# A change to a kernel

A Trainium2 kernel in raw Bass. Each change is traced through the code before it is run; then its result is given, and at the end why.

## The inputs

From the reference program:

~~~python
kernel_name = 'mk_macaron_d1_jaxref_r8_14dc1d'
~~~

The reference program's inputs, by name, type and shape:

~~~text
L0_attn_x: float32 [8, 256, 128]
L0_attn_WQ: float32 [128, 128]
L0_attn_bQ: float32 [128]
L0_attn_WK: float32 [128, 128]
L0_attn_bK: float32 [128]
L0_attn_WV: float32 [128, 128]
L0_attn_bV: float32 [128]
L0_attn_WO: float32 [8, 128]
L0_attn_bO: float32 [128]
L0_ffn_W_exp: float32 [128, 512]
L0_ffn_b_exp: float32 [512]
L0_ffn_up_weights: float32 [9, 256, 2, 2]
L0_ffn_up_bias: float32 [512]
L0_ffn_down_weights: float32 [9, 256, 2, 2]
L0_ffn_W_con: float32 [512, 128]
L0_ffn_b_con: float32 [128]
L0_ffn_down_bias: float32 [128]
~~~

## The kernel

This version passes the check below. Parts that the changes do not touch are left out, as marked.

~~~python
import concourse.bass as bass
from concourse import mybir
from contextlib import ExitStack
F32 = mybir.dt.float32
BF16 = mybir.dt.bfloat16
ALU = mybir.AluOpType
ACT = mybir.ActivationFunctionType
AX = mybir.AxisListType
B, S, D, H = 8, 256, 128, 16
DH = D // H
HID = 4 * D
C = HID // D
STAGES = HID.bit_length() - 1
EPS = 1e-5
SCALE = float(DH) ** -0.5
MASKED = -1e30
HH = H // 2
HP = HH // 2
J = S // 64
UNITS = 2 * B
PARTS = 3
ROWS = PARTS * PARTS * DH
VW = 32
MAX_AT = {3: 0, 0: 256, 2: 320}
EXP_AT = {3: 0, 0: 64, 1: 320}
def build(nc, x, WQ, bQ, WK, bK, WV, bV, WO, bO, W_exp, b_exp, up_w, up_b, down_w, W_con, b_con, down_b, out):
    ctx = ExitStack()
    with ctx:
        def sb(name, shape, dt=F32):
            return ctx.enter_context(nc.sbuf_tensor(name, shape, dt))
        def sem(name):
            return ctx.enter_context(nc.semaphore(name))
        X = sb("X", [128, B, 2, D])
        HT = sb("HT", [128, B, C, S])
        XNT = sb("XNT", [128, B, S])
        XN = sb("XN", [128, 2, 2, D])
        XN2T = sb("XN2T", [128, S])
        YS = sb("YS", [128, S])
        ST1 = sb("ST1", [128, 2 * B, 6])
        ST = sb("ST", [128, 2, 6])
        VE = sb("VE", [128, 2])
        MV1 = sb("MV1", [128, B, 2, 2])
        RS1 = sb("RS1", [128, B, 2])
        MV = sb("MV", [128, 2, 2])
        RS = sb("RS", [128, 2])
        POW = sb("POW", [128, B * 2])
        WUP = sb("WUP", [128, 2, HID])
        WDT = sb("WDT", [128, 2, HID])
        TM = sb("TM", [128, 2, HID])
        WDN = sb("WDN", [128, C, D])
        BW = sb("BW", [128, STAGES, 1024])
        PR = BW[:, :, :].rearrange("p s n -> p (s n)").bitcast(BF16)[:, 0:B * 2 * PARTS * S]\
            .rearrange("p (b q i t) -> p b q i t", b=B, q=2, i=PARTS)
        WQs = sb("WQs", [128, D])
        WKs = sb("WKs", [128, D])
        WVs = sb("WVs", [128, D])
        WQP = sb("WQP", [128, D])
        WKP = sb("WKP", [128, D])
        WOs = sb("WOs", [DH + 1, D])
        BV = sb("BV", [128, D])
        BVP = sb("BVP", [128, D // 2])
        ROW = sb("ROW", [C, 2, D])
        RTM = sb("RTM", [C, 2, D])
        RW = sb("RW", [C, STAGES - 2, 256])
        RCOL = sb("RCOL", [8, D])
        COL = sb("COL", [128, 12])
        CW = sb("CW", [128, 2, 2, 4])
        CT = sb("CT", [128, 3, C])
        BUP = sb("BUP", [128, C])
        BQS = sb("BQS", [128, 1])
        BY = sb("BY", [128, 2])
        IDF = sb("IDF", [128, 128])
        IDB = sb("IDB", [128, 128], BF16)
        TRI = sb("TRI", [128, 2, 128])
        MSK = sb("MSK", [128, 2, 4, 64], BF16)
        QKF = sb("QKF", [128, 2, 2, S])
        RES = sb("RES", [128, 2, 2, S])
        QS = sb("QS", [128, 4, HH, S], BF16)
        KS = sb("KS", [128, 4, HH, S], BF16)
        VA = sb("VA", [128, B, 2 * D])
        OWN = sb("OWN", [128, 2])
        VS = sb("VS", [128, 2, H // 2, J, VW])
        PX = HT[:, 0:5, :, :].rearrange("p b c t -> p (b c t)")\
            .rearrange("p (g k n) -> p g k n", g=2, k=5)
        ONES = sb("ONES", [128, 2], BF16)
        PM = sb("PM", [128, 2, 5, 8])
        NM = sb("NM", [128, HP, J])
        NR = sb("NR", [128, HP * J])
        MP = sb("MP", [128, 8, HP * J], BF16)
        ZC = sb("ZC", [128, HP * J])
        EPSC = sb("EPSC", [128, 2])
        HOLD = sb("HOLD", [128, 1])
        HOLDP = sb("HOLDP", [128, 1])
        MT = sb("MT", [PARTS * HP * J, 128], BF16)
        OT = sb("OT", [128, S])
        RD = sb("RD", [128, 2 * HH])
        ZH = sb("ZH", [128, 2, DH, H])
        Z = sb("Z", [128, 2, DH])
        ZT = sb("ZT", [DH + 1, S])
        P = [ctx.enter_context(nc.psum_tensor(f"P{i}", [128, 512], F32)) for i in range(8)]
        scr_q = nc.dram_tensor("scr_q", [B, ROWS + PARTS, H, S], BF16).ap()
        scr_k = nc.dram_tensor("scr_k", [B, PARTS * DH, H, S], BF16).ap()
        x_in = [sem(f"x_in{i}") for i in range(2)]
        w_in = sem("w_in")
        wup_in = sem("wup_in")
        wcon_in = sem("wcon_in")
        rcol_in = sem("rcol_in")
        cw_in = sem("cw_in")
        own_ready = sem("own_ready")
        vs_ready = sem("vs_ready")
        wqk_ready = sem("wqk_ready")
        idb_ready = sem("idb_ready")
        dn_stage = sem("dn_stage")
        col_t = sem("col_t")
        xc1_ready = sem("xc1_ready")
        rs1_ready = sem("rs1_ready")
        ve2_ready = sem("ve2_ready")
        ve3_ready = sem("ve3_ready")
        upw_in = [sem(f"upw_in{s}") for s in range(STAGES)]
        dnw_in = [sem(f"dnw_in{s}") for s in range(STAGES)]
        row_in = sem("row_in")
        const = sem("const")
        id_ready = sem("id_ready")
        tri_ready = sem("tri_ready")
        msk_ready = sem("msk_ready")
        dve_chain = sem("dve_chain")
        pool_chain = sem("pool_chain")
        ln1_stats = sem("ln1_stats")
        up_stage = sem("up_stage")
        wc_t = sem("wc_t")
        wdt_ready = sem("wdt_ready")
        wdn_t = sem("wdn_t")
        wdn_ready = sem("wdn_ready")
        row_folded = sem("row_folded")
        col_ready = sem("col_ready")
        bias_ready = sem("bias_ready")
        xn1_ready = sem("xn1_ready")
        t1_done = sem("t1_done")
        xnt1_ready = sem("xnt1_ready")
        up1_done = [sem(f"up1_done{c}") for c in range(C)]
# ... lines 141 to 161 left out
        zeros_out = sem("zeros_out")
        fills = sem("fills")
        stack_in = [sem(f"stack_in{u}") for u in range(4)]
        s1_done = [sem(f"s1_done{k}") for k in range(5)]
# ... lines 166 to 187 left out
        mv3_ready = sem("mv3_ready")
        rs3_ready = sem("rs3_ready")
        xn3_ready = sem("xn3_ready")
        t3_done = sem("t3_done")
        xnt3_ready = sem("xnt3_ready")
        up3_done = [sem(f"up3_done{c}") for c in range(C)]
        gelu3_done = [sem(f"gelu3_done{c}") for c in range(C)]
        down3_done = sem("down3_done")
        ys3_ready = sem("ys3_ready")
        yt3_done = sem("yt3_done")
        out_ready = sem("out_ready")
        out_sent = sem("out_sent")
        CONSTS = 6
        up_flat = up_w.rearrange("s k a c -> s (k a c)")
        down_flat = down_w.rearrange("s k a c -> s (k a c)")
        FIRST, LAST = 0, UNITS + 2
        LOOP_FROM, ROUNDS = 5, 2
        def steps(eng, step):
            for s in range(FIRST, LOOP_FROM):
                step(s, s, 0)
            with eng.Fori(0, ROUNDS) as it:
                for s in range(LOOP_FROM, LOOP_FROM + 4):
                    step(s, it * 4 + s, it)
            for s in range(LOOP_FROM + 4 * ROUNDS, LAST + 1):
                step(s, s, 0)
        def batches(eng, step, last=None):
            step(0, 0)
            step(1, 1)
            with eng.Fori(0, B // 2 - 2) as it:
                step(it * 2 + 2, 2)
                step(it * 2 + 3, 3)
            step(B - 2, B - 2)
            if last:
                last()
            else:
                step(B - 1, B - 1)
        def one(b):
            return bass.ds(b, 1)
        def xb(b):
            return X[:, one(b), :, :].rearrange("p o u d -> p (o u) d")
        def part(b, i):
            return PR[:, one(b), :, i, :].rearrange("p o q t -> p (o q) t")
        def max_in(eng, g, t):
            eng.wait_ge(mts_ready, t + 1)
            for par in range(2):
                eng.dma_start(QS[ROWS:ROWS + PARTS, g % 4, HP * par:HP * (par + 1), :]
                              .rearrange("i h t -> i (h t)"),
                              MT[:, 64 * par:64 * par + 64]).then_inc(m_in[g % 4], 16)
        def bank(g, k):
            return (5 * g + k) % 2
        def max_bank(g, k):
            return bank(g, k) + (2 if g < 2 else 0)
        def head(par, hp):
            return HP * par + hp
        block = ctx.enter_context(nc.Block())
        @block.sync
        def _(sp):
            def load_x(n):
                half = slice(n * B // 2, (n + 1) * B // 2)
                sp.dma_start(X[:, half, :, :].rearrange("p b u d -> p (b u) d"),
                             x[half].rearrange("b (u p) d -> p (b u) d", p=128)).then_inc(x_in[n], 16)
            load_x(0)
            sp.dma_start(WUP[:, 0, :], W_exp).then_inc(wup_in, 16)
            for s in range(STAGES):
                sp.dma_start(BW[:, s, :], up_flat[s].partition_broadcast(128)).then_inc(upw_in[s], 16)
                if s == 3:
                    load_x(1)
            for n in range(STAGES):
                sp.wait_ge(up_stage, n + 1)
                sp.dma_start(BW[:, n, :], down_flat[STAGES - 1 - n].partition_broadcast(128))\
                  .then_inc(dnw_in[n], 16)
                if n == 3:
                    for w, of in ((WQs[:, :], WQ), (WKs[:, :], WK), (WVs[:, :], WV), (WOs[0:DH, :], WO),
                                  (WOs[DH:DH + 1, :], bO.rearrange("(o n) -> o n", o=1)),
                                  (BV[:, :], bV.partition_broadcast(128))):
                        sp.dma_start(w, of).then_inc(w_in, 16)
            sp.wait_ge(fills, 2)
            sp.dma_start(scr_q[:, ROWS:ROWS + PARTS, :, :].rearrange("b r h t -> r b (h t)"),
                         QS[ROWS:ROWS + PARTS, 0:2, :, :].rearrange("r u h t -> r (u h t)").unsqueeze(1)
                         .to_broadcast([PARTS, B, H * S])).then_inc(zeros_out, 16)
            def load_unit(u, b, half):
                heads = slice(half * HH, (half + 1) * HH)
                sp.dma_start(QS[0:ROWS + PARTS, u, :, :].rearrange("p h t -> p (h t)"),
                             scr_q[one(b), :, heads, :].rearrange("o r h t -> (o r) (h t)"))\
                  .then_inc(stack_in[u], 16)
                src = scr_k[one(b), :, heads, :].rearrange("o r h t -> o r (h t)")
                sp.dma_start(KS[0:ROWS, u, :, :].rearrange("p h t -> p (h t)"),
                             src.to_broadcast([PARTS, PARTS * DH, HH * S])).then_inc(stack_in[u], 16)
            def parts_out(b, done):
                sp.wait_ge(part3_done, b + 1)
                for j in range(PARTS):
                    dst = scr_q[one(b), 0:ROWS, :, :].rearrange("o (i j d) h t -> j (o d h) i t", i=PARTS, j=PARTS)[j]
                    sp.dma_start(dst, PR[:, one(b), 0, :, :].rearrange("p o i t -> p (o i) t")).then_inc(done, 16)
                sp.dma_start(scr_k[one(b)].rearrange("o (j d) h t -> (o d h) j t", j=PARTS),
                             PR[:, one(b), 1, :, :].rearrange("p o i t -> p (o i) t")).then_inc(done, 16)
            for b in range(2):
                parts_out(b, scr_out[b])
# ... lines 285 to 306 left out
            with sp.Fori(0, B) as b:
                sp.wait_ge(out_ready, b + 1)
                sp.dma_start(out[one(b)].rearrange("o (u p) d -> p (o u) d", p=128), xb(b))\
                  .then_inc(out_sent, 16)
            sp.wait_ge(out_sent, 16 * B)
        @block.gpsimd
        def _(pool):
            chain = [0]
            def link(ins):
                chain[0] += 1
                ins.then_inc(pool_chain, 1)
                pool.wait_ge(pool_chain, chain[0])
            link(pool.memset(IDF[:, :], 0.0))
            pool.affine_select(out=IDF[:, :], in_=IDF[:, :], compare_op=ALU.not_equal, fill=1.0, base=0,
                               pattern=[[-1, 128]], channel_multiplier=1).then_inc(id_ready, 1)
            pool.memset(ONES[:, :], 1.0).then_inc(const, 1)
            pool.memset(ZC[:, :], 0.0).then_inc(const, 1)
            pool.memset(MP[:, :, :], 0.0).then_inc(const, 1)
            pool.memset(ZT[:, :], float(H)).then_inc(const, 1)
            pool.memset(POW[:, :], -0.5).then_inc(const, 1)
            pool.memset(EPSC[:, :], EPS).then_inc(const, 1)
            link(pool.memset(TRI[:, :, :], 0.0))
            pool.affine_select(out=TRI[:, 0, :], in_=TRI[:, 0, :], compare_op=ALU.is_ge, fill=MASKED,
                               base=0, pattern=[[-1, 128]], channel_multiplier=1).then_inc(tri_ready, 1)
            pool.affine_select(out=TRI[:, 1, :], in_=TRI[:, 1, :], compare_op=ALU.is_ge, fill=MASKED,
                               base=0, pattern=[[1, 128]], channel_multiplier=-1).then_inc(tri_ready, 1)
            pool.wait_ge(row_in, 32)
            for s in range(STAGES - 2):
                w = 2 ** s
                y = ROW[:, s % 2, :].rearrange("p (n a w) -> p n a w", a=2, w=w)
                W = RW[:, s, :].rearrange("p (n w a c) -> p n w a c", w=w, a=2, c=2)
                for i in range(2):
                    ins = pool.tensor_tensor(RTM[:, i, :].rearrange("p (n a w) -> p n a w", a=2, w=w),
                                             W[:, :, :, :, i].rearrange("p n w a -> p n a w"),
                                             y[:, :, i:i + 1, :].to_broadcast([C, D // (2 * w), 2, w]), ALU.mult)
                link(ins)
                ins = pool.tensor_tensor(ROW[:, (s + 1) % 2, :], RTM[:, 0, :], RTM[:, 1, :], ALU.add)
                if s < STAGES - 3:
                    link(ins)
            ins.then_inc(row_folded, 1)
            def rstd1(n):
                half = slice(n * B // 2, (n + 1) * B // 2)
                pool.wait_ge(ln1_stats, n + 1)
                link(pool.tensor_scalar(MV1[:, half, :, 1], MV1[:, half, :, 1], EPS, None, ALU.add))
                link(pool.tensor_tensor(RS1[:, half, :].rearrange("p b u -> p (b u)"),
                                        MV1[:, half, :, 1].rearrange("p b u -> p (b u)"), POW[:, 0:B], ALU.pow))
            def xn1(b, n):
                if n >= 2:
                    pool.wait_ge(t1_done, b - 1)
                xn = XN[:, n % 2, :, :]
                pool.tensor_tensor(xn, xb(b), MV1[:, one(b), :, 0:1].rearrange("p o u c -> p (o u) c")
                                   .to_broadcast([128, 2, D]), ALU.subtract).then_inc(xc1_ready, 1)
                pool.wait_ge(xc1_ready, b + 1)
                pool.tensor_tensor(xn, xn, RS1[:, one(b), :].rearrange("p o u -> p (o u)").unsqueeze(2)
                                   .to_broadcast([128, 2, D]), ALU.mult).then_inc(xn1_ready, 1)
            rstd1(0)
            pool.wait_ge(col_ready, 1)
            pool.wait_ge(cw_in, 32)
            for i in range(2):
                ins = pool.tensor_tensor(
                    CT[:, i, :].rearrange("p (n a) -> p n a", a=2), CW[:, 0, :, :]
                    .rearrange("p n (a c) -> p n a c", c=2)[:, :, :, i],
                    COL[:, 0:C].rearrange("p (n c) -> p n c", c=2)[:, :, i:i + 1].to_broadcast([128, 2, 2]), ALU.mult)
            link(ins)
            link(pool.tensor_tensor(CT[:, 2, :], CT[:, 0, :], CT[:, 1, :], ALU.add))
            for i in range(2):
                ins = pool.tensor_tensor(
                    CT[:, i, :].rearrange("p (a n) -> p n a", a=2), CW[:, 1, :, :]
                    .rearrange("p n (a c) -> p n a c", c=2)[:, :, :, i],
                    CT[:, 2, :].rearrange("p (c n) -> p n c", c=2)[:, :, i:i + 1].to_broadcast([128, 2, 2]), ALU.mult)
            link(ins)
            link(pool.tensor_tensor(CT[:, 2, :], CT[:, 0, :], CT[:, 1, :], ALU.add))
            pool.tensor_tensor(BUP[:, :], CT[:, 2, :], COL[:, 4:8], ALU.add).then_inc(bias_ready, 1)
            pool.tensor_scalar(BQS[:, :], COL[:, 8:9], SCALE, None, ALU.mult).then_inc(bias_ready, 1)
            link(pool.tensor_tensor(BY[:, 0:1], COL[:, 10:11], COL[:, 11:12], ALU.add))
            pool.tensor_scalar(BY[:, 1:2], BY[:, 0:1], 0.5, None, ALU.mult).then_inc(bias_ready, 1)
            xn1(0, 0)
            xn1(1, 1)
            with pool.Fori(1, B // 4) as it:
                xn1(it * 2, 2)
                xn1(it * 2 + 1, 3)
            rstd1(1)
            with pool.Fori(B // 4, B // 2) as it:
                xn1(it * 2, 2)
                xn1(it * 2 + 1, 3)
            link(pool.memset(VS[:, :, :, :, :], 0.0))
            for par in range(2):
                at = VW // 2 * par + DH
                ins = pool.memset(VS[64 * par:64 * par + 64, :, :, :, at:at + 1]
                                  .rearrange("p b a j w -> p (b a j) w"), 1.0)
            link(ins)
            def rstd2(b):
                pool.wait_ge(mv2_ready, b + 1)
                pool.tensor_tensor(VE[:, :], MV[:, :, 1], EPSC[:, :], ALU.add).then_inc(ve2_ready, 1)
                pool.wait_ge(ve2_ready, b + 1)
                pool.tensor_tensor(RS[:, :], VE[:, :], POW[:, 0:2], ALU.pow).then_inc(rs2_ready, 1)
            def split_max(g, t):
                nm = NM[:, :, :].rearrange("p a j -> p (a j)")
                pool.wait_ge(nm_ready, t + 1)
                if g >= 1:
                    pool.wait_ge(mt_done, t)
                pool.tensor_tensor(MP[:, 0, :], nm, ZC[:, :], ALU.add).then_inc(mp1, 1)
                pool.wait_ge(mp1, t + 1)
                pool.tensor_tensor(NR[:, :], nm, MP[:, 0, :], ALU.subtract).then_inc(mp2, 1)
                pool.wait_ge(mp2, t + 1)
                pool.tensor_tensor(MP[:, 1, :], NR[:, :], ZC[:, :], ALU.add).then_inc(mp3, 1)
                pool.wait_ge(mp3, t + 1)
                pool.tensor_tensor(MP[:, 2, :], NR[:, :], MP[:, 1, :], ALU.subtract).then_inc(mp_ready, 1)
            def half2(b, n):
                if n + 2 < B:
                    rstd2(b + 2)
                if n == B - 1:
                    split_max(0, 0)
                    split_max(1, 1)
                pool.wait_ge(part1_done, b + 1)
                if n >= 2:
                    pool.wait_ge(part3_done, b - 1)
                pool.tensor_tensor(RES[:, n % 2, :, :], QKF[:, n % 2, :, :], part(b, 0), ALU.subtract)\
                    .then_inc(res_ready, 1)
            rstd2(0)
            rstd2(1)
            batches(pool, half2)
            def rstd3(b):
                pool.wait_ge(mv3_ready, b + 1)
                pool.tensor_tensor(VE[:, :], MV[:, :, 1], EPSC[:, :], ALU.add).then_inc(ve3_ready, 1)
                pool.wait_ge(ve3_ready, b + 1)
                pool.tensor_tensor(RS[:, :], VE[:, :], POW[:, 0:2], ALU.pow).then_inc(rs3_ready, 1)
            def step(s, t, it):
                b = s // 2
# ... lines 436 to 439 left out
                if s % 2 == 0 and 0 <= b < B:
                    if b >= 2:
                        pool.wait_ge(pv_done, t - 2)
                    pool.tensor_tensor(HOLDP[:, :], ZC[:, 0:1], ZC[:, 0:1], ALU.add)
                    n = H // 2 * J
                    pool.tensor_tensor(VS[:, b % 2, :, :, :].rearrange("p a j (c w) -> p (a j) c w", c=2)[:, :, :, 0:DH],
                                       VA[:, one(2 * it + b), :].rearrange("p o (n d) -> p (o n) d", d=DH)
                                       .unsqueeze(2).to_broadcast([128, n, 2, DH]),
                                       OWN[:, :].unsqueeze(1).unsqueeze(3).to_broadcast([128, n, 2, DH]),
                                       ALU.mult).then_inc(vs_ready, 1)
            pool.wait_ge(vb_ready, B)
            pool.wait_ge(own_ready, 2)
            steps(pool, step)
        @block.scalar
        def _(act):
            act.dma_start(ROW[:, 0, :], b_exp.rearrange("(c n) -> c n", c=C)).then_inc(row_in, 16)
            act.dma_start(RW[:, :, :], up_flat[0:STAGES - 2].rearrange("s (c n) -> c s n", c=C))\
                .then_inc(row_in, 16)
            act.dma_start(WDN[:, :, :], W_con.rearrange("(c p) e -> p c e", p=128)).then_inc(wcon_in, 16)
            act.dma_start(RCOL[0:C, :], up_b.rearrange("(c n) -> c n", c=C)).then_inc(rcol_in, 16)
            for n, v in ((4, bQ), (5, bK)):
                act.dma_start(RCOL[n:n + 1, :].rearrange("o (d h) -> o d h", h=H),
                              v.rearrange("(o h d) -> o d h", o=1, h=H),
                               allow_slow_non_contiguous=True).then_inc(rcol_in, 16)
            for n, v in ((6, b_con), (7, down_b)):
                act.dma_start(RCOL[n:n + 1, :], v.rearrange("(o n) -> o n", o=1)).then_inc(rcol_in, 16)
            for m in range(2):
                act.dma_start(CW[:, m, :, :], up_w[STAGES - 2 + m].rearrange("(n p) a c -> p n (a c)", p=128))\
                    .then_inc(cw_in, 16)
            act.wait_ge(const, CONSTS)
            for dst, of in ((KS, ONES[:, :].bitcast(F32)), (QS, ZC[:, 0:1])):
                dst = dst[:, :, :, :].rearrange("p u h t -> p (u h t)").bitcast(F32)
                act.activation(dst, of.to_broadcast([128, 4 * HH * S // 2]), ACT.Copy).then_inc(fills, 1)
            act.wait_ge(wc_t, 1)
            act.activation(WDT[:, 0, :], P[7][:, :], ACT.Copy).then_inc(wdt_ready, 1)
            act.wait_ge(col_t, 1)
            act.activation(COL[:, 0:12], P[6][:, 0:12], ACT.Copy).then_inc(col_ready, 1)
            act.activation(IDB[:, :], IDF[:, :], ACT.Copy).then_inc(idb_ready, 1)
            act.wait_ge(tri_ready, 2)
            for par in range(2):
                rows = slice(64 * par, 64 * par + 64)
                for m in range(2):
                    act.activation(MSK[rows, m, :, :], TRI[rows, m, 64 * par:64 * par + 64].unsqueeze(1)
                                   .to_broadcast([64, 4, 64]), ACT.Copy).then_inc(msk_ready, 1)
            def gelu(b, c, ps, up_done, gelu_done):
                act.wait_ge(up_done[c], b + 1)
                act.activation(HT[:, one(b), c, :].rearrange("p o t -> p (o t)"), ps[:, 0:S],
                               ACT.Gelu, bias=BUP[:, c:c + 1]).then_inc(gelu_done[c], 1)
            def xnt(b, ps, t_done, ready):
                act.wait_ge(t_done, b + 1)
                act.activation(XNT[:, one(b), :].rearrange("p o t -> p (o t)"), ps[:, 0:S], ACT.Copy)\
                   .then_inc(ready, 1)
            def ys(b, ps, down_done, ready):
                act.wait_ge(down_done, b + 1)
                act.activation(YS[:, :], ps[:, 0:S], ACT.Identity, bias=BY[:, 1:2], scale=0.5)\
                   .then_inc(ready, 1)
            xnt(0, P[0], t1_done, xnt1_ready)
            act.wait_ge(bias_ready, 3)
            xnt(1, P[0], t1_done, xnt1_ready)
            def gelus1(b, n):
                gelu(b, 0, P[1], up1_done, gelu1_done)
                gelu(b, 1, P[2], up1_done, gelu1_done)
                if n + 2 < B:
                    xnt(b + 2, P[0], t1_done, xnt1_ready)
                gelu(b, 2, P[3], up1_done, gelu1_done)
                gelu(b, 3, P[4], up1_done, gelu1_done)
# ... lines 506 to 510 left out
            act.wait_ge(w_in, 16 * 6)
            for dst, w in ((WQP, WQs), (WKP, WKs)):
                act.activation(dst[:, :].rearrange("k (d h) -> k d h", h=H),
                               w[:, :].rearrange("k (h d) -> k d h", h=H), ACT.Copy).then_inc(wqk_ready, 1)
            def ys1(b, first=False):
                if not first:
                    act.wait_ge(yt1_done, b)
                ys(b, P[5], down1_done, ys1_ready)
            def xn2t(b, first=False):
                if not first:
                    act.wait_ge(v_done, b)
                act.wait_ge(t2_done, b + 1)
                act.activation(XN2T[:, :], P[0][:, 0:S], ACT.Copy).then_inc(xn2t_ready, 1)
            def qk(b, n):
                if n >= 2:
                    act.wait_ge(res_ready, b - 1)
                if n == 0:
                    act.wait_ge(dn_stage, STAGES)
                act.wait_ge(qk_done, b + 1)
                for m, (bias, scale) in enumerate(((BQS[:, :], SCALE), (COL[:, 9:10], 1.0))):
                    for dst in (QKF[:, n % 2, m, :], part(b, 0)[:, m, :]):
                        ins = act.activation(dst, P[7][:, m * S:(m + 1) * S], ACT.Identity,
                                             bias=bias, scale=scale)
                ins.then_inc(part1_done, 1)
            def max_t(t):
                act.wait_ge(mt_done, t + 1)
                act.activation(MT[:, :], P[5][0:PARTS * HP * J, 0:64].bitcast(BF16), ACT.Copy)\
                   .then_inc(mts_ready, 1)
            def half2(b, n):
                xn2t(b, n == 0)
                if n + 2 < B:
                    ys1(b + 2)
                qk(b, n)
# ... lines 544 to 548 left out
            def exps(g, k, t):
                act.wait_ge(s2_done[k], t)
                act.activation(PX[:, g % 2, k, :], P[2 + bank(g, k)][:, :], ACT.Exp).then_inc(exp_done[k], 1)
            def ffn2(b, n):
                for c in range(C):
                    gelu(b, c, P[c], up3_done, gelu3_done)
                if n >= 1:
                    ys3(b - 1, n == 1)
                if n == 2:
                    xnt(B - 1, P[5][:, S:2 * S], t3_done, xnt3_ready)
            def ys3(b, first=False, ps=P[4]):
                if not first:
                    act.wait_ge(yt3_done, b)
                ys(b, ps, down3_done, ys3_ready)
            def step(s, t, it):
                def ex(k):
                    if 0 <= s < UNITS:
                        exps(s, k, t + 1)
# ... lines 567 to 579 left out
                if s % 2 and 0 <= b < B:
                    act.wait_ge(zt_done, 2 * it + (b + 1))
                    if b >= 1:
                        act.wait_ge(wo_done, 2 * it + b)
                    act.activation(ZT[0:DH, :], P[7][0:DH, 0:S], ACT.Copy).then_inc(zts_ready, 1)
                if s == UNITS:
                    ffn2(0, 0)
                if 0 <= s - 1 < UNITS:
                    act.wait_ge(pv_done, t)
                    if s >= 2:
                        act.wait_ge(ott_done, t - 1)
                    act.activation(OT[:, :], P[4][:, 0:S], ACT.Copy).then_inc(ot_ready, 1)
                ex(4)
                if s > UNITS:
                    ffn2(s - UNITS, s - UNITS)
            steps(act, step)
            with act.Fori(3, B - 1) as b:
                ffn2(b, 3)
            ffn2(B - 1, B - 1)
            ys3(B - 1, ps=P[7])
        @block.vector
        def _(dve):
            chain = [0]
            def link(ins):
                chain[0] += 1
                ins.then_inc(dve_chain, 1)
                dve.wait_ge(dve_chain, chain[0])
            def stats1(half):
                dve.wait_ge(x_in[half], 16)
                tiles = range(half * B, half * B + B)
                for n in tiles:
                    ins = dve.bn_stats(ST1[:, n, :], X[:, n // 2, n % 2, :])
                link(ins)
                for n in tiles:
                    ins = dve.bn_aggr(MV1[:, n // 2, n % 2, :], ST1[:, n, :])
                ins.then_inc(ln1_stats, 1)
            link(dve.memset(OWN[:, :], 0.0))
            for par in range(2):
                dve.memset(OWN[64 * par:64 * par + 64, par:par + 1], 1.0).then_inc(own_ready, 1)
            stats1(0)
            def stage(W, y, o, w, transposed, done):
                yv = y.rearrange("p (n a w) -> p n a w", a=2, w=w)
                Wv = W.rearrange("p (n w a c) -> p n w a c", w=w, a=2, c=2)
                for i in range(2):
                    wv = Wv[:, :, :, :, i].rearrange("p n w a -> p n a w") if not transposed else \
                        Wv[:, :, :, i, :].rearrange("p n w a -> p n a w")
                    ins = dve.tensor_tensor(TM[:, i, :].rearrange("p (n a w) -> p n a w", a=2, w=w), wv,
                                            yv[:, :, i:i + 1, :].to_broadcast([128, HID // (2 * w), 2, w]), ALU.mult)
                link(ins)
                ins = dve.tensor_tensor(o, TM[:, 0, :], TM[:, 1, :], ALU.add)
                done(ins)
            dve.wait_ge(wup_in, 16)
            for s in range(STAGES):
                dve.wait_ge(upw_in[s], 16)
                def done(ins):
                    ins.then_inc(up_stage, 1)
                    dve.wait_ge(up_stage, s + 1)
                stage(BW[:, s, :], WUP[:, s % 2, :], WUP[:, (s + 1) % 2, :], 2 ** s, False, done)
            stats1(1)
            dve.wait_ge(wdt_ready, 1)
            for n in range(STAGES):
                dve.wait_ge(dnw_in[n], 16)
                def done(ins):
                    ins.then_inc(dn_stage, 1)
                    dve.wait_ge(dn_stage, n + 1)
                stage(BW[:, n, :], WDT[:, n % 2, :], WDT[:, (n + 1) % 2, :], 2 ** (STAGES - 1 - n), True, done)
            dve.wait_ge(wdn_t, 1)
            dve.tensor_copy(WDN[:, :, :].rearrange("p c e -> p (c e)"), P[7][:, :]).then_inc(wdn_ready, 1)
            dve.wait_ge(w_in, 16 * 6)
            def stats(b, st_done, mv_done):
                for u in range(2):
                    ins = dve.bn_stats(ST[:, u, :], X[:, one(b), u, :].rearrange("p o d -> p (o d)"))
                ins.then_inc(st_done, 1)
                dve.wait_ge(st_done, b + 1)
                dve.memset(HOLD[:, :], 0.0)
                for u in range(2):
                    ins = dve.bn_aggr(MV[:, u, :], ST[:, u, :])
                ins.then_inc(mv_done, 1)
            def normalise(b, n, rs_ready, left, ready):
                if n >= 2:
                    dve.wait_ge(left, b - 1)
                dve.wait_ge(rs_ready, b + 1)
                for u in range(2):
                    ins = dve.tensor_scalar(XN[:, n % 2, u, :], X[:, one(b), u, :].rearrange("p o d -> p (o d)"),
                                            MV[:, u, 0:1], RS[:, u:u + 1], ALU.subtract, ALU.mult)
                ins.then_inc(ready, 1)
            def x1_stats(b):
                dve.wait_ge(yt1_done, b + 1)
                dve.tensor_tensor(xb(b), xb(b), P[6][:, 0:S].rearrange("p (u d) -> p u d", u=2), ALU.add)\
                   .then_inc(x1_done, 1)
                dve.wait_ge(x1_done, b + 1)
                dve.memset(HOLD[:, :], 0.0)
                stats(b, st2, mv2_ready)
            def v_blocks(b):
                dve.wait_ge(v_done, b + 1)
                dve.tensor_tensor(VA[:, one(b), :].rearrange("p o (a j d) -> p (o a) j d", j=J, d=DH),
                                  P[1][:, 0:S].rearrange("p (j a d) -> p a j d", j=J, d=DH),
                                  BVP[:, :].rearrange("p (a d) -> p a d", d=DH).unsqueeze(2)
                                  .to_broadcast([128, H // 2, J, DH]), ALU.add).then_inc(vb_ready, 1)
            def parts(b, n):
                dve.wait_ge(res_ready, b + 1)
                dve.tensor_copy(part(b, 1), RES[:, n % 2, :, :]).then_inc(part2_done, 1)
                dve.wait_ge(part2_done, b + 1)
                dve.tensor_tensor(part(b, 2), RES[:, n % 2, :, :], part(b, 1), ALU.subtract)\
                   .then_inc(part3_done, 1)
            for par in range(2):
                rows = slice(64 * par, 64 * par + 64)
                ins = dve.tensor_copy(
                    BVP[rows, :].rearrange("p (f n) -> p f n", f=2),
                    BV[rows, :].rearrange("p (f c n) -> p f c n", f=2, c=2)[:, :, par, :])
            link(ins)
            def maxima(g, k, t):
                dve.wait_ge(s1_done[k], t)
                dve.tensor_reduce(PM[:, g % 2, k, :], P[max_bank(g, k)][:, :].rearrange("p (n w) -> p n w", w=64),
                                  AX.X, ALU.max).then_inc(max_done[k], 1)
            def neg_max(g, t):
                if g >= 1:
                    dve.wait_ge(mp2, t)
                dve.wait_ge(max_done[4], t + 1)
                pm = PM[:, g % 2, :, :]
                for j, of in ((3, pm[:, 0:HP, 0:4]), (0, pm[:, 0:HP, 4:5]), (2, pm[:, 0:HP, 5:8]),
                              (1, pm[:, HP, :].rearrange("p (a j) -> p a j", j=2))):
                    ins = dve.tensor_reduce(NM[:, :, j], of, AX.X, ALU.max, negate=True)
                ins.then_inc(nm_ready, 1)
            def norm2(b, n):
                normalise(b, n, rs2_ready, t2_done, xn2_ready)
            def half2(b, n):
                v_blocks(b)
                if n + 2 < B:
                    x1_stats(b + 2)
                if 1 <= n < B - 2:
                    parts(b - 1, n - 1)
                if n + 2 < B:
                    norm2(b + 2, n + 2)
            def first_maxima():
                for k in range(5):
                    maxima(0, k, 1)
                neg_max(0, 0)
                maxima(1, 0, 2)
                maxima(1, 1, 2)
                v_blocks(B - 1)
                for k in range(2, 5):
                    maxima(1, k, 2)
                neg_max(1, 1)
                parts(B - 3, B - 3)
# ... lines 725 to 728 left out
            def stats3(b):
                dve.wait_ge(x2_done, b + 1)
                dve.memset(HOLD[:, :], 0.0)
                stats(b, st3, mv3_ready)
            def result(b):
                dve.wait_ge(yt3_done, b + 1)
                dve.tensor_tensor(xb(b), xb(b), P[6][:, 0:S].rearrange("p (u d) -> p u d", u=2), ALU.add)\
                   .then_inc(out_ready, 1)
            def step(s, t, it):
                def mx(k):
                    if 0 <= s + 2 < UNITS:
                        maxima(s + 2, k, t + 3)
                mx(0)
                b = (s - 4) // 2
                if s % 2 == 0 and 0 <= b < B:
                    dve.wait_ge(wo_done, 2 * it + (b + 1))
                    x = xb(2 * it + b)
                    dve.tensor_tensor(x, x, P[7][:, S:2 * S].rearrange("p (u d) -> p u d", u=2), ALU.add)\
                       .then_inc(x2_done, 1)
                if s < 2:
# ... lines 749 to 755 left out
                if 0 <= g < UNITS:
# ... lines 757 to 759 left out
                    dve.wait_ge(rd_ready, t - 1)
                    at = HH * (g % 2)
                    dve.tensor_tensor(ZH[:, :, :, at:at + HH].rearrange("p u d h -> p u h d"),
                                      P[6][:, 0:2 * 128].rearrange("p (u h w) -> p u h w", u=2, w=VW // 2)[:, :, :, 0:DH],
                                      RD[:, :].rearrange("p (u h) -> p u h", u=2).unsqueeze(3)
                                      .to_broadcast([128, 2, HH, DH]), ALU.mult).then_inc(zh_ready, 1)
                    if g % 2:
                        dve.wait_ge(zh_ready, t - 1)
                        if g >= 2:
                            dve.wait_ge(zt_done, 2 * it + g // 2)
                        dve.tensor_reduce(Z[:, :, :].rearrange("p u d -> p (u d)"),
                                          ZH[:, :, :, :].rearrange("p u d h -> p (u d) h"),
                                          AX.X, ALU.add).then_inc(z_ready, 1)
                mx(3)
                mx(4)
# ... lines 775 to 785 left out
        def _(pe):
# ... lines 787 to 792 left out
            pe.wait_ge(row_folded, 1)
            pe.transpose(P[6][:, 0:C], ROW[:, (STAGES - 2) % 2, :], IDF[0:C, 0:C])
            pe.transpose(P[6][:, C:C + 8], RCOL[:, :], IDF[0:8, 0:8]).then_inc(col_t, 1)
            def t_x(b, ps, ready, left, done, first, slot):
                pe.wait_ge(ready, b + 1)
                if not first:
                    pe.wait_ge(left, b)
                for u in range(2):
                    ins = pe.transpose(ps[:, u * 128:(u + 1) * 128], XN[:, slot, u, :], IDF[:, :])
                ins.then_inc(done, 1)
            def up(b, c, ps, ready, gelu_done, done, first=False):
                if c == 0:
                    pe.wait_ge(ready, b + 1)
                if not first:
                    pe.wait_ge(gelu_done[c], b)
                pe.matmul(ps[:, 0:S], WUP[:, STAGES % 2, c * 128:(c + 1) * 128],
                          XNT[:, one(b), :].rearrange("p o t -> p (o t)"), start=True, stop=True)\
                  .then_inc(done[c], 1)
            def down(b, ps, gelu_done, ys_ready, done, first=False):
                if not first:
                    pe.wait_ge(ys_ready, b)
                for c in range(C):
                    pe.wait_ge(gelu_done[c], b + 1)
                    ins = pe.matmul(ps[:, 0:S], WDN[:, c, :],
                                    HT[:, one(b), c, :].rearrange("p o t -> p (o t)"),
                                    start=c == 0, stop=c == C - 1)
                ins.then_inc(done, 1)
            def t_y(b, ys_ready, left, done, first=False):
                pe.wait_ge(ys_ready, b + 1)
                if not first:
                    pe.wait_ge(left, b)
                for u in range(2):
                    ins = pe.transpose(P[6][:, u * 128:(u + 1) * 128], YS[:, u * 128:(u + 1) * 128], IDF[:, :])
                ins.then_inc(done, 1)
            def up1(b, c, first=False):
                up(b, c, P[1 + c], xnt1_ready, gelu1_done, up1_done, first)
            def t_x1(b, n):
                t_x(b, P[0], xn1_ready, xnt1_ready, t1_done, n == 0, n % 2)
            def half1(b, n):
                up1(b, 0, n == 0)
                up1(b, 1, n == 0)
                if n + 2 < B:
                    t_x1(b + 2, n + 2)
                up1(b, 2, n == 0)
                up1(b, 3, n == 0)
            t_x1(0, 0)
            t_x1(1, 1)
            pe.wait_ge(up_stage, STAGES)
            batches(pe, half1)
            pe.wait_ge(dn_stage, STAGES)
            for c in range(C):
                ins = pe.transpose(P[7][:, c * 128:(c + 1) * 128],
# ... lines 845 to 847 left out
            def t_x2(b, n):
                t_x(b, P[0], xn2_ready, xn2t_ready, t2_done, n == 0, n % 2)
# ... lines 850 to 865 left out
            def down1(b, first=False):
                down(b, P[5], gelu1_done, ys1_ready, down1_done, first)
            def t_y1(b, first=False):
                t_y(b, ys1_ready, x1_done, yt1_done, first)
            def mask(ps, m, cols, first):
                n = cols // 64
                return pe.matmul(ps, IDB[:, :], MSK[:, m, 0:n, :], start=first, stop=False, skip_group_check=True)
# ... lines 873 to 895 left out
            def max_t(g, t):
                pe.wait_ge(mp_ready, t + 1)
                if g >= 1:
                    pe.wait_ge(mts_ready, t)
                pe.transpose(P[5][:, 0:64].bitcast(BF16),
                             MP[:, :, :].rearrange("p i n -> p (i n)"), IDB[:, :]).then_inc(mt_done, 1)
            def half2(b, n):
# ... lines 903 to 908 left out
                if n == B - 2:
                    pe.wait_ge(gelu1_done[C - 1], B)
                    pe.wait_ge(fills, 2)
                    pe.wait_ge(msk_ready, 4)
                    pe.wait_ge(idb_ready, 1)
                    scores_max(0, 0, 1, 0)
                    scores_max(0, 1, 1, 0)
            def first_scores():
                t_x2(B - 1, B - 1)
                for k in range(2, 5):
                    scores_max(0, k, 1, 0)
                qkv(B - 1)
                scores_max(1, 0, 2, 0)
                scores_max(1, 1, 2, 0)
                max_t(0, 0)
                for k in range(2, 5):
                    scores_max(1, k, 2, 0)
# ... lines 926 to 971 left out
            def t_x3(b, n):
                t_x(b, P[5][:, S:2 * S], xn3_ready, xnt3_ready, t3_done, n == 0, n % 2)
            def down3(b, first=False):
                down(b, P[4], gelu3_done, ys3_ready, down3_done, first)
            def t_y3(b, first=False):
                t_y(b, ys3_ready, out_ready, yt3_done, first)
            def up3(b, n, chunks):
                for c in chunks:
                    up(b, c, P[c], xnt3_ready, gelu3_done, up3_done, n == 0)
            def ffn2(b, n):
                up3(b, n, range(0, 2))
                if n >= 2:
                    t_y3(b - 2, n == 2)
                up3(b, n, range(2, 4))
                if n >= 1:
                    down3(b - 1, n == 1)
            def step(s, t, it):
                def s1(k):
                    if 0 <= s + 2 < UNITS:
                        scores_max(s + 2, k, t + 3, it)
                def s2(k):
                    if 0 <= s < UNITS:
                        scores_exp(s, k, t + 1, it)
# ... lines 995 to 1062 left out
_INS = ["x", "WQ", "bQ", "WK", "bK", "WV", "bV", "WO", "bO"]
_FFN = ["W_exp", "b_exp", "up_weights", "up_bias", "down_weights", "W_con", "b_con", "down_bias"]
def kernel(**inputs):
# ... lines 1066 to 1071 left out
    for name in ["L0_attn_" + n for n in _INS] + ["L0_ffn_" + n for n in _FFN]:
        a = np.ascontiguousarray(inputs[name])
        arrays[name] = a
        args.append(nc.dram_tensor(name, a.shape, mb.dt.from_np(a.dtype), kind="ExternalInput").ap())
    out = nc.dram_tensor("out", (B, S, D), F32, kind="ExternalOutput").ap()
# ... lines 1077 to 1079 left out
~~~

## The check

Each version is built for the chip and then run in the instruction-level simulator with its race detector on. The run must end, and the outputs must be finite and agree with the reference within bounds. A version can fail by a data race, a semaphore race, a deadlock, NaN or inf, wrong values, a read of memory that it has not written, or a refusal by the build. The simulator fills memory that was never written with NaN and refuses most reads of bytes that still belong to an earlier tile.

## Change 1, to the kernel above

~~~diff
--- before.py
+++ after.py
@@ -36,10 +36,10 @@
         XN = sb("XN", [128, 2, 2, D])
         XN2T = sb("XN2T", [128, S])
         YS = sb("YS", [128, S])
-        ST1 = sb("ST1", [128, 2 * B, 6])
+        SUM1 = sb("SUM1", [128, 2, 2 * B])
         ST = sb("ST", [128, 2, 6])
         VE = sb("VE", [128, 2])
-        MV1 = sb("MV1", [128, B, 2, 2])
+        MV1 = sb("MV1", [128, 2, B, 2])
         RS1 = sb("RS1", [128, B, 2])
         MV = sb("MV", [128, 2, 2])
         RS = sb("RS", [128, 2])
@@ -82,7 +82,6 @@
         VS = sb("VS", [128, 2, H // 2, J, VW])
         PX = HT[:, 0:5, :, :].rearrange("p b c t -> p (b c t)")\
             .rearrange("p (g k n) -> p g k n", g=2, k=5)
-        ONES = sb("ONES", [128, 2], BF16)
         PM = sb("PM", [128, 2, 5, 8])
         NM = sb("NM", [128, HP, J])
         NR = sb("NR", [128, HP * J])
@@ -125,6 +124,8 @@
         msk_ready = sem("msk_ready")
         dve_chain = sem("dve_chain")
         pool_chain = sem("pool_chain")
+        ln1_sum = sem("ln1_sum")
+        ln1_mean = sem("ln1_mean")
         ln1_stats = sem("ln1_stats")
         up_stage = sem("up_stage")
         wc_t = sem("wc_t")
@@ -197,7 +198,7 @@
         yt3_done = sem("yt3_done")
         out_ready = sem("out_ready")
         out_sent = sem("out_sent")
-        CONSTS = 6
+        CONSTS = 5
         up_flat = up_w.rearrange("s k a c -> s (k a c)")
         down_flat = down_w.rearrange("s k a c -> s (k a c)")
         FIRST, LAST = 0, UNITS + 2
@@ -246,12 +247,11 @@
                 half = slice(n * B // 2, (n + 1) * B // 2)
                 sp.dma_start(X[:, half, :, :].rearrange("p b u d -> p (b u) d"),
                              x[half].rearrange("b (u p) d -> p (b u) d", p=128)).then_inc(x_in[n], 16)
-            load_x(0)
             sp.dma_start(WUP[:, 0, :], W_exp).then_inc(wup_in, 16)
             for s in range(STAGES):
                 sp.dma_start(BW[:, s, :], up_flat[s].partition_broadcast(128)).then_inc(upw_in[s], 16)
-                if s == 3:
-                    load_x(1)
+                if s in (1, 4):
+                    load_x(s // 4)
             for n in range(STAGES):
                 sp.wait_ge(up_stage, n + 1)
                 sp.dma_start(BW[:, n, :], down_flat[STAGES - 1 - n].partition_broadcast(128))\
@@ -319,7 +319,6 @@
             link(pool.memset(IDF[:, :], 0.0))
             pool.affine_select(out=IDF[:, :], in_=IDF[:, :], compare_op=ALU.not_equal, fill=1.0, base=0,
                                pattern=[[-1, 128]], channel_multiplier=1).then_inc(id_ready, 1)
-            pool.memset(ONES[:, :], 1.0).then_inc(const, 1)
             pool.memset(ZC[:, :], 0.0).then_inc(const, 1)
             pool.memset(MP[:, :, :], 0.0).then_inc(const, 1)
             pool.memset(ZT[:, :], float(H)).then_inc(const, 1)
@@ -330,8 +329,15 @@
                                base=0, pattern=[[-1, 128]], channel_multiplier=1).then_inc(tri_ready, 1)
             pool.affine_select(out=TRI[:, 1, :], in_=TRI[:, 1, :], compare_op=ALU.is_ge, fill=MASKED,
                                base=0, pattern=[[1, 128]], channel_multiplier=-1).then_inc(tri_ready, 1)
+            def mean1(n):
+                half = slice(n * B // 2, (n + 1) * B // 2)
+                pool.wait_ge(ln1_sum, n + 1)
+                pool.tensor_scalar(MV1[:, 0, half, :].rearrange("p b u -> p (b u)"), SUM1[:, 0, n * B:(n + 1) * B],
+                                   -1.0 / D, None, ALU.mult).then_inc(ln1_mean, 1)
             pool.wait_ge(row_in, 32)
             for s in range(STAGES - 2):
+                if s == STAGES - 3:
+                    mean1(0)
                 w = 2 ** s
                 y = ROW[:, s % 2, :].rearrange("p (n a w) -> p n a w", a=2, w=w)
                 W = RW[:, s, :].rearrange("p (n w a c) -> p n w a c", w=w, a=2, c=2)
@@ -347,18 +353,19 @@
             def rstd1(n):
                 half = slice(n * B // 2, (n + 1) * B // 2)
                 pool.wait_ge(ln1_stats, n + 1)
-                link(pool.tensor_scalar(MV1[:, half, :, 1], MV1[:, half, :, 1], EPS, None, ALU.add))
-                link(pool.tensor_tensor(RS1[:, half, :].rearrange("p b u -> p (b u)"),
-                                        MV1[:, half, :, 1].rearrange("p b u -> p (b u)"), POW[:, 0:B], ALU.pow))
+                var = MV1[:, 1, half, :].rearrange("p b u -> p (b u)")
+                link(pool.tensor_scalar(var, SUM1[:, 1, n * B:(n + 1) * B], 1.0 / D, EPS, ALU.mult, ALU.add))
+                link(pool.tensor_tensor(RS1[:, half, :].rearrange("p b u -> p (b u)"), var, POW[:, 0:B], ALU.pow))
             def xn1(b, n):
                 if n >= 2:
                     pool.wait_ge(t1_done, b - 1)
                 xn = XN[:, n % 2, :, :]
-                pool.tensor_tensor(xn, xb(b), MV1[:, one(b), :, 0:1].rearrange("p o u c -> p (o u) c")
-                                   .to_broadcast([128, 2, D]), ALU.subtract).then_inc(xc1_ready, 1)
+                pool.tensor_tensor(xn, xb(b), MV1[:, 0, one(b), :].rearrange("p o u -> p (o u)").unsqueeze(2)
+                                   .to_broadcast([128, 2, D]), ALU.add).then_inc(xc1_ready, 1)
                 pool.wait_ge(xc1_ready, b + 1)
                 pool.tensor_tensor(xn, xn, RS1[:, one(b), :].rearrange("p o u -> p (o u)").unsqueeze(2)
                                    .to_broadcast([128, 2, D]), ALU.mult).then_inc(xn1_ready, 1)
+            mean1(1)
             rstd1(0)
             pool.wait_ge(col_ready, 1)
             pool.wait_ge(cw_in, 32)
@@ -389,6 +396,8 @@
             with pool.Fori(B // 4, B // 2) as it:
                 xn1(it * 2, 2)
                 xn1(it * 2 + 1, 3)
+            for dst, v in ((QS, 0.0), (KS, 1.0 + 0x3F80 / 2 ** 23)):
+                pool.memset(dst[:, :, :, :].rearrange("p u h t -> p (u h t)").bitcast(F32), v).then_inc(fills, 1)
             link(pool.memset(VS[:, :, :, :, :], 0.0))
             for par in range(2):
                 at = VW // 2 * par + DH
@@ -467,13 +476,26 @@
                 act.dma_start(CW[:, m, :, :], up_w[STAGES - 2 + m].rearrange("(n p) a c -> p n (a c)", p=128))\
                     .then_inc(cw_in, 16)
             act.wait_ge(const, CONSTS)
-            for dst, of in ((KS, ONES[:, :].bitcast(F32)), (QS, ZC[:, 0:1])):
-                dst = dst[:, :, :, :].rearrange("p u h t -> p (u h t)").bitcast(F32)
-                act.activation(dst, of.to_broadcast([128, 4 * HH * S // 2]), ACT.Copy).then_inc(fills, 1)
+            junk = HT[:, :, :, :].rearrange("p b c t -> p (b c t)").rearrange("p (n d) -> p n d", d=D)
+            def sums1(n):
+                act.wait_ge(x_in[n], 16)
+                for m in range(n * B, (n + 1) * B):
+                    ins = act.activation(junk[:, m, :], X[:, m // 2, m % 2, :], ACT.Copy, accum_out=SUM1[:, 0, m:m + 1])
+                ins.then_inc(ln1_sum, 1)
+            def squares1(n):
+                act.wait_ge(ln1_mean, n + 1)
+                for m in range(n * B, (n + 1) * B):
+                    ins = act.activation(junk[:, 2 * B + m, :], X[:, m // 2, m % 2, :], ACT.Square,
+                                         bias=MV1[:, 0, m // 2, m % 2:m % 2 + 1], accum_out=SUM1[:, 1, m:m + 1])
+                ins.then_inc(ln1_stats, 1)
+            sums1(0)
+            sums1(1)
+            squares1(0)
             act.wait_ge(wc_t, 1)
             act.activation(WDT[:, 0, :], P[7][:, :], ACT.Copy).then_inc(wdt_ready, 1)
             act.wait_ge(col_t, 1)
             act.activation(COL[:, 0:12], P[6][:, 0:12], ACT.Copy).then_inc(col_ready, 1)
+            squares1(1)
             act.activation(IDB[:, :], IDF[:, :], ACT.Copy).then_inc(idb_ready, 1)
             act.wait_ge(tri_ready, 2)
             for par in range(2):
@@ -604,19 +626,6 @@
                 chain[0] += 1
                 ins.then_inc(dve_chain, 1)
                 dve.wait_ge(dve_chain, chain[0])
-            def stats1(half):
-                dve.wait_ge(x_in[half], 16)
-                tiles = range(half * B, half * B + B)
-                for n in tiles:
-                    ins = dve.bn_stats(ST1[:, n, :], X[:, n // 2, n % 2, :])
-                link(ins)
-                for n in tiles:
-                    ins = dve.bn_aggr(MV1[:, n // 2, n % 2, :], ST1[:, n, :])
-                ins.then_inc(ln1_stats, 1)
-            link(dve.memset(OWN[:, :], 0.0))
-            for par in range(2):
-                dve.memset(OWN[64 * par:64 * par + 64, par:par + 1], 1.0).then_inc(own_ready, 1)
-            stats1(0)
             def stage(W, y, o, w, transposed, done):
                 yv = y.rearrange("p (n a w) -> p n a w", a=2, w=w)
                 Wv = W.rearrange("p (n w a c) -> p n w a c", w=w, a=2, c=2)
@@ -635,7 +644,6 @@
                     ins.then_inc(up_stage, 1)
                     dve.wait_ge(up_stage, s + 1)
                 stage(BW[:, s, :], WUP[:, s % 2, :], WUP[:, (s + 1) % 2, :], 2 ** s, False, done)
-            stats1(1)
             dve.wait_ge(wdt_ready, 1)
             for n in range(STAGES):
                 dve.wait_ge(dnw_in[n], 16)
~~~

### Trace

1. The hunks in order:
   - `ST1` is replaced by `SUM1 [128, 2, 16]`, and `MV1` changes from `[128, B, 2, 2]` to `[128, 2, B, 2]`.
   - `ONES` is removed, and `CONSTS` goes from 6 to 5.
   - Semaphores `ln1_sum` and `ln1_mean` are added.
   - On sync, the `x` loads move into the `up_flat` loop at s = 1 and s = 4.
   - On gpsimd, the `ONES` memset goes and `mean1` is added. `rstd1` and `xn1` are rewritten, `mean1(1)` is called before `rstd1(0)`, and the `QS`/`KS` fills move here.
   - On scalar, the fills go, and `sums1`/`squares1` are added with `junk` inside `HT`.
   - On vector, `stats1` and both its calls go, together with the three lines that write `OWN` and increment `own_ready`.

2. Space and counts. `SUM1` takes 128 bytes per partition against 384 for `ST1`, `MV1` keeps its size, and `ONES` is freed, so no space question arises. The gpsimd memsets that increment `const` are now `ZC`, `MP`, `ZT`, `POW`, `EPSC`, five in all, which matches `CONSTS = 5`. `ACT.Copy` no longer reads `ONES` in the printed code.

3. Loads. `if s in (1, 4): load_x(s // 4)` gives `load_x(0)` at s = 1 and `load_x(1)` at s = 4. Each half is loaded once and `x_in[n]` reaches 16. STAGES is 512.bit_length() - 1 = 9, so both trips occur.

4. Scalar statistics, by hand. `sums1(0)` waits `x_in[0]` and runs m = 0..7, writing `junk[:, 0..7]` and `SUM1[:, 0, 0..7]`. `sums1(1)` does m = 8..15. `squares1(0)` writes `junk[:, 16..23]`, and `squares1(1)` writes `junk[:, 24..31]`. `HT` holds 8*4*256 = 8192 words, 64 rows of 128, so row 31 is inside. `X[:, m // 2, m % 2, :]` agrees with `MV1[:, 0, m // 2, m % 2]`. The bias is a `[128, 1]` fp32 pointer holding minus the mean, and the Trainium skill (ScalarE: Activation LUTs) gives `func(scale * in + bias)` with an accumulator output, so Square sums (x - mean)^2 as intended.

5. Does a cycle arise among `ln1_sum`, `ln1_mean` and `ln1_stats`?
   - `mean1(0)` on gpsimd runs at s = STAGES - 3 = 6, after the s = 5 add has been linked, and waits `ln1_sum` >= 1.
   - Scalar gives 1 and 2 before `squares1(0)`, which waits `ln1_mean` >= 1.
   - Gpsimd then completes the row fold and calls `mean1(1)` with `ln1_sum` at 2. `rstd1(0)` needs `ln1_stats` 1, from `squares1(0)`.
   - `col_t` needs `row_folded`, which precedes `mean1(1)`. `squares1(1)` needs `ln1_mean` 2, already ahead of the `col_ready` wait on gpsimd.
   - The lines before the `row_folded` wait on PE, which lead to `wc_t`, are left out. Nothing printed ties them to these semaphores.

   The chain makes progress.

6. Values of the statistics. `mean1` stores -sum/D in plane 0, `rstd1` computes sumsq/D + EPS in plane 1 and raises it to -0.5, and `xn1` now adds plane 0. The sign is consistent. The gpsimd read of `MV1` plane 0 in `xn1` follows `ln1_stats` n + 1, which scalar raises only after waiting for `ln1_mean` n + 1, so the gpsimd write is complete.

7. Could `junk` disturb `HT`? Gelu for b = 0 covers rows 0..7, b = 1 rows 8..15, b = 2 rows 16..23, b = 3 rows 24..31. All writers are scalar. Rows 24..31 are the latest junk, and `gelu(3, ...)` waits `up1_done` for batch 3, which needs `xnt1_ready`, raised by scalar instructions behind `squares1(1)` on its queue. The Trainium skill states that queue is strict FIFO, and the gelu follows a round trip through PE. The later reads by `down` wait on `gelu1_done`. No fault shows here.

8. Fills. The `KS` constant 1.0 + 0x3F80/2^23 has bits 0x3F803F80, two bf16 ones; `QS` gets zero. Each view is 4*8*256/2 = 4096 fp32 words. They are issued after the `xn1` loops, whose `t1_done` comes from `half1`. Sync waits `fills` 2 before writing `scr_q`, and PE waits `fills` 2 in `half2` at n == B - 2. Both follow on the far side, and no printed wait of the `xn1` loops depends on `fills`.

9. The removed vector block, read for its signals. The old lines were `link(dve.memset(OWN[:, :], 0.0))` and, for two values of `par`, `dve.memset(OWN[64 * par:...], 1.0).then_inc(own_ready, 1)`. They took `own_ready` from 0 to 2. Is there a replacement? The gpsimd hunks add `mean1`, the fills and the new `rstd1`/`xn1` forms. The scalar hunks add `sums1` and `squares1`. No added line names `OWN` or `own_ready`. The left-out stretches are unchanged by the diff, and the printed code's `own_ready` target of 2 is exactly met by the two removed increments.

10. The waits that remain. Gpsimd still has:
    - `pool.wait_ge(vb_ready, B)`
    - `pool.wait_ge(own_ready, 2)`
    - `steps(pool, step)`

    With the increments gone, `own_ready` stays at 0 and the second wait can never be met. Gpsimd stops before `steps`, so the tensor_tensor that multiplies by `OWN[:, :]` and increments `vs_ready` never issues. The first `VS` fill for batch 0 therefore never takes the values of `VA`, and the step that would raise `vs_ready` to 1 is unreachable. Printed downstream waits such as `act.wait_ge(pv_done, t)` and finally `sp.wait_ge(out_ready, b + 1)` depend on the attention product; the PE lines consuming `vs_ready` are left out. Independently of them, gpsimd itself never ends.

11. Does the unwritten `OWN` show first as a read of unwritten memory? Its only printed read is behind the blocked wait, so it is never reached. The other vector removals leave no missing signal: `ln1_stats` is now raised by scalar, and `link` numbering starts afresh at 1 with the first `stage`.

12. Weighing. The statistics move, the reordered loads, the fills and the junk area close on the printed lines. The one fault is the loss of both `own_ready` increments while `pool.wait_ge(own_ready, 2)` stays, and it holds on every schedule. The forecast is a run that never ends, with gpsimd waiting for `own_ready` to reach 2.

Verdict before the run: it deadlocks (chance of passing: 3 in 100).

### Result

The version deadlocked.

~~~text
DeadlockException: Deadlock detected!
simulate(): machine quiescent with 14 timeline(s) still parked — deadlock:
  The program has branches, so an instruction said to be still to come may never run.
  Core 0: PL is stuck at I-568 (EventSemaphore, just before kernel.py:417): own_ready (Sem107) is 0 and must be >= 2. Nothing found on this core adds to it.
  Core 0: ACT is stuck at I-1022 (Activation, kernel.py:559): mt_done (Sem206) is 2 and must be >= 3. PE I-2717 (Matmult, kernel.py:908) would add 1, but comes 1 instruction after I-2716, w
~~~

## Trying a fix

Step 10 found this fault. The message's PL wait, `own_ready` at 0 and needing 2 with nothing adding to it, is that step's `pool.wait_ge(own_ready, 2)`. The ACT wait on `mt_done`, 2 of 3, is likely downstream; its line is cut after I-2716.

~~~diff
--- before.py
+++ after.py
@@ -627,4 +627,7 @@
                 ins.then_inc(dve_chain, 1)
                 dve.wait_ge(dve_chain, chain[0])
+            link(dve.memset(OWN[:, :], 0.0))
+            for par in range(2):
+                dve.memset(OWN[64 * par:64 * par + 64, par:par + 1], 1.0).then_inc(own_ready, 1)
             def stage(W, y, o, w, transposed, done):
                 yv = y.rearrange("p (n a w) -> p n a w", a=2, w=w)
~~~

The three lines write all of `OWN`, with `link` ordering the zeros before the ones, and raise `own_ready` to exactly 2. `link` takes count 1 here and the first `stage` takes 2, so the `dve_chain` counts stay consistent. No space is added and the statistics stay off vector. The remaining risk is a fault behind the blocked wait, in the attention steps that this run never reached; those lines are unchanged, so a pass is likely. Chance of passing: 90 in 100.

The patched version passed the check.

The run shows that restoring the three vector lines cures the fault. By the diff, they add no order beyond that of the kernel before the change. The patched version was not run on a chip. It gives up only the removal of the `OWN` set-up; the statistics stay off vector. Calling scalar's wait downstream leans on left-out lines, and was marked likely.

## Why change 1 failed

The deciding rule comes from the semaphores themselves: a wait for at least a count ends only if increments raise the count that far. Before the change, the set-up lines next to `stats1(0)` met the wait and also wrote the 0/1 pattern that gpsimd multiplies by, so a repair that only raised the count would leave that operand unwritten. A chip would hang too: the Trainium skill (Debugging Trainium Hangs) names unsatisfiable semaphore waits as a usual cause of kernel hangs.

The trace in hindsight. The forecast was right, by the right cause. Steps 9 and 10 decided it, and both hold. The result bears out step 5, since gpsimd got past the `ln1_sum` and `ln1_stats` waits to reach `own_ready`. The patched version, which keeps the rest of the change, also settles the doubts on the statistics, the junk rows in `HT` and the moved fills, for the simulator only. Step 10 left the PE lines consuming `vs_ready` open, and step 5 left the lines before the `row_folded` wait open; neither carried the verdict. Step 8 is inexact in one clause: the first two counts of `t1_done` come from `t_x1(0, 0)` and `t_x1(1, 1)`, which PE runs before `half1`.

To carry over. When a change deletes lines, list every semaphore those lines increment and every buffer they write, then look for a surviving wait or read that no remaining line serves.
